# Linear cross-attention and low-rank feed-forward block over 16 batch pairs

A Trainium2 kernel in raw Bass, and a series of changes to it. Each change is traced through the code, then its result is given.

The kernel handles two batches at a time, 16 pairs in all, with each engine running its own program in one block. `steps` runs `step(p, par)` for `p` from -1 to 15; within a step eight slots `u` interleave the key softmax of pair `p + 1`, the query softmax of pair `p`, and the output, normalisation and feed-forward work of pairs `p - 1` to `p - 3`, and a tail on each engine drains the last pairs. Weight preparation, including the scaled `Vh_sb` with its parts `Vh_hi` and `Vh_lo` and the product built by `w_eff`, is threaded through the first steps. The eight PSUM banks are shared by name between stages, and SBUF tensors are single or indexed by pair or slot. Cross-engine order is kept by explicit semaphore counts, which are waited for by value.

## The inputs

The reference program's inputs, by name, type and shape:

~~~text
x: float32 [32, 64, 512]
ctx_4096: float32 [32, 64, 512]
L0_xattn_Wq: float32 [512, 64]
L0_xattn_Wk: float32 [512, 64]
L0_xattn_Wv: float32 [512, 64]
L0_xattn_Wo: float32 [64, 512]
L0_xattn_bo: float32 [64]
L0_xattn_g: float32 [1, 64, 1]
L0_ffn_U_top: float32 [512, 64]
L0_ffn_S_top: float32 [64]
L0_ffn_Vh_top: float32 [64, 512]
L0_ffn_U_tail: float32 [512, 448]
L0_ffn_S_tail: float32 [448]
L0_ffn_Vh_tail: float32 [448, 512]
L0_ffn_U_tail_r: float32 [512, 4]
L0_ffn_S_tail_r: float32 [4]
L0_ffn_Vh_tail_r: float32 [4, 512]
L0_ffn_alpha: float32 [64]
L0_ffn_beta: float32 [64]
L0_ffn_D: float32 [4]
L0_ffn_R: float32 [4, 4]
L0_ffn_bias: float32 [512]
~~~

## The kernel

This version passes the check below.

~~~python
from contextlib import ExitStack
import concourse.bass as bass
from concourse import mybir
ALU = mybir.AluOpType
ACT = mybir.ActivationFunctionType
AX = mybir.AxisListType
F32 = mybir.dt.float32
F32R = mybir.dt.float32r
P = 128
BATCH, C, N = 32, 64, 512
HEADS, DH = 8, 64
HID = HEADS * DH
PAIRS = BATCH // 2
TILES = HID // P
CHUNKS = N // P
U = 2 * TILES
R_TOP, R_INT = 64, 4
R_TAIL = N - R_TOP
SCALE = float(DH) ** -0.5
LN_EPS = 1e-5
NORM_EPS = 1e-12
BANK = 512
N_PREP = 15
DVE_SHIFT = (1, 2)
def xattn_ffn(nc, x, ctx, Wq, Wk, Wv, Wo, bo, g, U_top, S_top, Vh_top, U_tail, S_tail, Vh_tail,
              U_tail_r, S_tail_r, Vh_tail_r, alpha, beta, D, R, bias, out):
    es = ExitStack()
    with es:
        def sb(name, shape, dt=F32):
            return es.enter_context(nc.sbuf_tensor(name, shape, dt))
        def sem(name):
            return es.enter_context(nc.semaphore(name))
        def bank(name):
            return es.enter_context(nc.psum_tensor(name, [P, BANK], F32))
        ps_kl = bank("ps_kl")
        ps_ql = bank("ps_ql")
        ps_kt = bank("ps_kt")
        ps_qt = bank("ps_qt")
        ps_m = bank("ps_m")
        ps_o = bank("ps_o")
        ps_x0 = bank("ps_x0")
        ps_x1 = bank("ps_x1")
        prep_banks = 2 * [ps_o, ps_ql, ps_qt, ps_x0] + [ps_o, ps_ql, ps_qt] + [ps_o, ps_x0, ps_o, ps_o]
        ident = sb("ident", [P, P])
        ident_r = sb("ident_r", [P, P], F32R)
        batch_of = sb("batch_of", [P, 2])
        minus_half = sb("minus_half", [P, 2 * CHUNKS])
        U_sb = sb("U_sb", [P, 4, N])
        Ur_sb = sb("Ur_sb", [P, 4, R_INT])
        UT_hi = sb("UT_hi", [P, 4, N], F32R)
        UT_lo = sb("UT_lo", [P, 4, N], F32R)
        Vh_sb = sb("Vh_sb", [P, 4, N])
        Vh_hi = sb("Vh_hi", [P, 4, N], F32R)
        Vh_lo = sb("Vh_lo", [P, 4, N], F32R)
        Vhr_sb = sb("Vhr_sb", [R_INT, N])
        R_sb = sb("R_sb", [R_INT, R_INT])
        s_col = sb("s_col", [P, 4])
        head_col = sb("head_col", [R_TOP, 4])
        tail_col = sb("tail_col", [R_INT, 3])
        BmT = sb("BmT", [R_INT, N])
        RBmT = sb("RBmT", [R_INT, N])
        Wff_hi = sb("Wff_hi", [P, 4, N], F32R)
        Wff_lo = sb("Wff_lo", [P, 4, N], F32R)
        Wq_dup = sb("Wq_dup", [P, TILES, 2 * C])
        Wk_dup = sb("Wk_dup", [P, TILES, 2 * C])
        WqT_hi = sb("WqT_hi", [P, HID], F32R)
        WqT_lo = sb("WqT_lo", [P, HID], F32R)
        WkT_hi = sb("WkT_hi", [P, HID], F32R)
        WkT_lo = sb("WkT_lo", [P, HID], F32R)
        Wv_sb = sb("Wv_sb", [P, TILES, C])
        Wo_sb = sb("Wo_sb", [C, HID])
        WoT = sb("WoT", [P, TILES, C])
        VO = sb("VO", [P, HEADS, 2, C])
        g_col = sb("g_col", [P, 1])
        g8 = sb("g8", [P, 1])
        bo_col = sb("bo_col", [P, 1])
        bias_bc = sb("bias_bc", [P, N])
        xin = sb("xin", [P, N])
        cin = sb("cin", [P, N])
        xres = sb("xres", [P, N])
        xhat = sb("xhat", [P, N])
        x_hi = sb("x_hi", [P, N], F32R)
        x_lo = sb("x_lo", [P, N], F32R)
        c_hi = sb("c_hi", [P, N], F32R)
        c_lo = sb("c_lo", [P, N], F32R)
        xs = [sb(f"xs{i}", [P, 2, N], F32R) for i in range(2)]
        cs = [sb(f"cs{i}", [P, 2, N], F32R) for i in range(2)]
        ctxT = [sb(f"ctxT{i}", [P, CHUNKS, P]) for i in range(2)]
        st1 = sb("st1", [P, 6])
        mv1 = sb("mv1", [P, 2])
        var1 = sb("var1", [P, 1])
        rstd1 = sb("rstd1", [P, 1])
        nm_k = sb("nm_k", [P, U])
        sum_k = [sb(f"sum_k{i}", [P, TILES, 2]) for i in range(2)]
        rk = sb("rk", [P, TILES, 2])
        ek = [sb(f"ek{i}", [P, N]) for i in range(2)]
        ekT = [sb(f"ekT{i}", [P, CHUNKS, P]) for i in range(4)]
        nm_q = [sb(f"nm_q{i}", [P, HEADS], F32R) for i in range(2)]
        eq = [sb(f"eq{i}", [P, HEADS, DH]) for i in range(4)]
        sum_q = [sb(f"sum_q{i}", [P, HEADS]) for i in range(4)]
        rq = [sb(f"rq{i}", [P, HEADS]) for i in range(4)]
        qn = [sb(f"qn{i}", [P, HEADS, DH]) for i in range(4)]
        qT = [sb(f"qT{i}", [P, TILES, P]) for i in range(8)]
        M_sb = sb("M_sb", [P, HID])
        G_sb = [sb(f"G_sb{i}", [P, TILES, 2, C]) for i in range(2)]
        o_sb = sb("o_sb", [P, N])
        o_sq = sb("o_sq", [P, N])
        ssq_c = sb("ssq_c", [P, CHUNKS, 2])
        rnorm = sb("rnorm", [P, CHUNKS, 2])
        on_sb = sb("on_sb", [P, N])
        x1 = sb("x1", [P, N])
        x1b = sb("x1b", [P, N])
        st2 = sb("st2", [P, 6])
        mv2 = sb("mv2", [P, 2])
        var2 = sb("var2", [P, 1])
        rstd2 = sb("rstd2", [P, 1])
        x1hat = sb("x1hat", [P, N])
        zT_hi = sb("zT_hi", [P, 4, P], F32R)
        zT_lo = sb("zT_lo", [P, 4, P], F32R)
        y = sb("y", [P, N])
        wk_in = sem("wk_in")
        wq_in = sem("wq_in")
        wo_in = sem("wo_in")
        wv_in = sem("wv_in")
        u_in = sem("u_in")
        s_in = sem("s_in")
        v_in = sem("v_in")
        r_in = sem("r_in")
        b_in = sem("b_in")
        vh_s, vh_hi, vh_lo = sem("vh_s"), sem("vh_hi"), sem("vh_lo")
        const_a = sem("const_a")
        prep_col = sem("prep_col")
        prep_mm = sem("prep_mm")
        prep_sb = sem("prep_sb")
        prep_hi = sem("prep_hi")
        xin_in, cin_in, xres_in = sem("xin_in"), sem("cin_in"), sem("xres_in")
        x_mv, x_var, x_rs, x_hat = sem("x_mv"), sem("x_var"), sem("x_rs"), sem("x_hat")
        x_hi_ok, x_lo_ok, c_hi_ok, c_lo_ok = sem("x_hi_ok"), sem("x_lo_ok"), sem("c_hi_ok"), sem("c_lo_ok")
        xs_in, cs_in = sem("xs_in"), sem("cs_in")
        k_logits, k_max, k_exp = sem("k_logits"), sem("k_max"), sem("k_exp")
        k_tr, k_trsb = sem("k_tr"), sem("k_trsb")
        ctx_tr, ctx_trsb = sem("ctx_tr"), sem("ctx_trsb")
        m_done, m_sb, rk_ok = sem("m_done"), sem("m_sb"), sem("rk_ok")
        g_done, g_sb = sem("g_done"), sem("g_sb")
        q_logits, q_max, q_shift, q_exp = sem("q_logits"), sem("q_max"), sem("q_shift"), sem("q_exp")
        q_sum, q_rec, q_norm, q_tr, q_trsb = sem("q_sum"), sem("q_rec"), sem("q_norm"), sem("q_tr"), sem("q_trsb")
        o_done, o_ok, sq_ok, ssq_done = sem("o_done"), sem("o_ok"), sem("sq_ok"), sem("ssq_done")
        ssq_ok, rn_ok, rn_bc = sem("ssq_ok"), sem("rn_ok"), sem("rn_bc")
        on_ok, x1_ok, x1b_ok = sem("on_ok"), sem("x1_ok"), sem("x1b_ok")
        z_mv, z_var, z_rs, z_ok = sem("z_mv"), sem("z_var"), sem("z_rs"), sem("z_ok")
        z_tr, z_hi, z_lo = sem("z_tr"), sem("z_hi"), sem("z_lo")
        ffn_done, y_ok, y_out = sem("ffn_done"), sem("y_ok"), sem("y_out")
        x_d = x.rearrange("(q b) c n -> q (b c) n", b=2)
        ctx_d = ctx.rearrange("(q b) c n -> q (b c) n", b=2)
        out_d = out.rearrange("(q b) c n -> q (b c) n", b=2)
        def wait(eng, s, value):
            if isinstance(value, int) and value <= 0:
                return
            eng.wait_ge(s, value)
        def upto(count, last=PAIRS):
            return min(count, last) if isinstance(count, int) else count
        def on(q):
            return not isinstance(q, int) or 0 <= q < PAIRS
        def steps(eng, step):
            for p in range(-1, 3):
                step(p, p % 2)
            with eng.Fori(1, PAIRS // 2 - 2) as i:
                step(2 * i + 1, 1)
                step(2 * i + 2, 0)
            for p in range(PAIRS - 3, PAIRS):
                step(p, p % 2)
        Y, Z, L = PAIRS - 3, PAIRS - 2, PAIRS - 1
        first_runs = {(-1, 0): (3, 4), (-1, 1): (5,), (-1, 2): (6, 7), (-1, 3): (8, 9), (-1, 4): (10,)}
        w_eff_runs = {(-1, 5): (0, 0), (-1, 6): (0, 1), (-1, 7): (1, 0), (0, 0): (1, 1),
                      (0, 1): (2, 0), (0, 2): (2, 1), (0, 4): (3, 0), (0, 5): (3, 1)}
        block = es.enter_context(nc.Block())
        U_LOADS, S_LOADS, V_LOADS, R_LOADS, B_LOADS = 2, 9, 3, 3, 5
        @block.sync
        def _(sp):
            def load(dst, src, s):
                sp.dma_start(dst, src).then_inc(s, 16)
            def col(v):
                return v.rearrange("(n a) -> n a", a=1)
            def load_cin(q):
                wait(sp, c_lo_ok, q)
                wait(sp, c_hi_ok, q)
                wait(sp, ctx_tr, q)
                sp.dma_start(cin[:], ctx_d[q]).then_inc(cin_in, 16)
            def load_xin(q):
                wait(sp, x_hat, q)
                sp.dma_start(xin[:], x_d[q]).then_inc(xin_in, 16)
            def stack(q, par, hi, lo, hi_ok, lo_ok, dst, landed):
                wait(sp, hi_ok, q + 1)
                wait(sp, lo_ok, q + 1)
                for b in range(2):
                    sp.dma_start(dst[par][0:C, b, :].bitcast(F32), hi[b * C:(b + 1) * C, :].bitcast(F32)).then_inc(landed, 16)
                    sp.dma_start(dst[par][C:P, b, :].bitcast(F32), lo[b * C:(b + 1) * C, :].bitcast(F32)).then_inc(landed, 16)
            def load_twice(dst, src, s):
                for d in range(2):
                    load(dst[:, :, d * C:(d + 1) * C], src.rearrange("(t p) c -> p t c", p=P), s)
            load(cin[:], ctx_d[0], cin_in)
            load_twice(Wk_dup, Wk, wk_in)
            load(xin[:], x_d[0], xin_in)
            load_twice(Wq_dup, Wq, wq_in)
            load(Wo_sb[:], Wo, wo_in)
            stack(0, 0, c_hi, c_lo, c_hi_ok, c_lo_ok, cs, cs_in)
            load(Wv_sb[:], Wv.rearrange("(t p) c -> p t c", p=P), wv_in)
            load(U_sb[:, :, 0:R_TOP], U_top.rearrange("(t p) r -> p t r", p=P), u_in)
            load(U_sb[:, :, R_TOP:N], U_tail.rearrange("(t p) r -> p t r", p=P), u_in)
            load(head_col[:, 0:1], col(S_top), s_in)
            load(head_col[:, 1:2], col(alpha), s_in)
            load(head_col[:, 2:3], col(beta), s_in)
            load(s_col[R_TOP:P, 0:1], col(S_tail[0:P - R_TOP]), s_in)
            for t in range(1, 4):
                load(s_col[:, t:t + 1], col(S_tail[t * P - R_TOP:(t + 1) * P - R_TOP]), s_in)
            load(tail_col[:, 0:1], col(S_tail_r), s_in)
            load(tail_col[:, 1:2], col(D), s_in)
            load(Vh_sb[0:R_TOP, 0, :], Vh_top, v_in)
            load(Vh_sb[R_TOP:P, 0, :], Vh_tail[0:P - R_TOP, :], v_in)
            load(Vh_sb[:, 1:4, :], Vh_tail[P - R_TOP:R_TAIL, :].rearrange("(t p) i -> p t i", p=P), v_in)
            load(Ur_sb[:], U_tail_r.rearrange("(t p) r -> p t r", p=P), r_in)
            load(R_sb[:], R, r_in)
            load(Vhr_sb[:], Vh_tail_r, r_in)
            for b in range(2):
                load(bo_col[b * C:(b + 1) * C, :], col(bo), b_in)
                load(g_col[b * C:(b + 1) * C, :], g[0], b_in)
            load(bias_bc[:], bias.rearrange("(a n) -> a n", a=1).to_broadcast([P, N]), b_in)
            def step(p, par):
                if on(p + 2):
                    load_cin(p + 2)
                    load_xin(p + 2)
                if on(p + 1):
                    stack(p + 1, 1 - par, x_hi, x_lo, x_hi_ok, x_lo_ok, xs, xs_in)
                if on(p + 2):
                    stack(p + 2, par, c_hi, c_lo, c_hi_ok, c_lo_ok, cs, cs_in)
                if on(p - 3):
                    store(p - 3)
                if on(p - 1):
                    load_xres(p - 1)
            def store(q):
                sp.wait_ge(y_ok, q + 1)
                sp.dma_start(out_d[q], y[:]).then_inc(y_out, 16)
            def load_xres(q):
                wait(sp, x1_ok, q)
                sp.dma_start(xres[:], x_d[q]).then_inc(xres_in, 16)
            steps(sp, step)
            load_xres(L)
            store(Y)
            store(Z)
            store(L)
            sp.wait_ge(y_out, 16 * PAIRS)
        @block.gpsimd
        def _(pool):
            pool.memset(ident[:], 0.0).then_inc(const_a, 1)
            pool.memset(batch_of[:], 0.0).then_inc(const_a, 1)
            pool.memset(minus_half[:], -0.5).then_inc(const_a, 1)
            pool.wait_ge(const_a, 3)
            pool.affine_select(out=ident[:], in_=ident[:], compare_op=ALU.not_equal, fill=1.0, base=0,
                               pattern=[[-1, P]], channel_multiplier=1).then_inc(const_a, 1)
            for b in range(2):
                pool.wait_ge(const_a, 4 + b)
                pool.memset(batch_of[b * C:(b + 1) * C, b:b + 1], 1.0).then_inc(const_a, 1)
            pool.wait_ge(const_a, 6)
            def c_low(q):
                pool.wait_ge(c_hi_ok, q + 1)
                wait(pool, cs_in, 64 * q)
                pool.tensor_tensor(c_lo[:], cin[:], c_hi[:], ALU.subtract).then_inc(c_lo_ok, 1)
            def x_low(q):
                pool.wait_ge(x_hi_ok, q + 1)
                wait(pool, xs_in, 64 * q)
                pool.tensor_tensor(x_lo[:], xhat[:], x_hi[:], ALU.subtract).then_inc(x_lo_ok, 1)
            c_low(0)
            def x_rstd(q):
                pool.wait_ge(x_var, q + 1)
                pool.tensor_tensor(rstd1[:], var1[:], minus_half[:, 0:1], ALU.pow).then_inc(x_rs, 1)
            def norm(q, u):
                v = U * q + u
                pool.wait_ge(q_rec, v + 1)
                wait(pool, q_tr, v - 3)
                pool.tensor_tensor(qn[u % 4][:], eq[u % 4][:], rq[u % 4][:].unsqueeze(2).to_broadcast([P, HEADS, DH]),
                                   ALU.mult).then_inc(q_norm, 1)
            def norm_pow(q):
                pool.wait_ge(ssq_ok, q + 1)
                pool.tensor_tensor(rnorm[:], ssq_c[:], minus_half[:].rearrange("p (j b) -> p j b", b=2),
                                   ALU.pow).then_inc(rn_ok, 1)
            def z_rstd(q):
                pool.wait_ge(z_var, q + 1)
                pool.tensor_tensor(rstd2[:], var2[:], minus_half[:, 0:1], ALU.pow).then_inc(z_rs, 1)
            def x1_bias(q):
                pool.wait_ge(x1_ok, q + 1)
                wait(pool, y_ok, q)
                pool.tensor_tensor(x1b[:], x1[:], bias_bc[:], ALU.add).then_inc(x1b_ok, 1)
            def o_square(q):
                pool.wait_ge(o_ok, q + 1)
                wait(pool, ssq_done, q)
                pool.tensor_tensor(o_sq[:], o_sb[:], o_sb[:], ALU.mult).then_inc(sq_ok, 1)
            def step(p, par):
                for u in range(U):
                    if u > 0 and on(p):
                        norm(p, u - 1)
                    if u == 0 and on(p - 1):
                        norm(p - 1, U - 1)
                    if u == 0 and on(p + 1):
                        x_rstd(p + 1)
                    if u == 1 and on(p - 2):
                        norm_pow(p - 2)
                    if u == 2 and on(p + 1):
                        x_low(p + 1)
                    if u == 3 and on(p + 2) and on(p):
                        c_low(p + 2)
                    if u == 4 and on(p - 2):
                        z_rstd(p - 2)
                    if u == 6 and on(p - 2):
                        x1_bias(p - 2)
                    if u == 7 and on(p - 1):
                        o_square(p - 1)
                    if isinstance(p, int) and p == -1 and u in (3, 4):
                        for k in (2 * u - 6, 2 * u - 5):
                            pool.wait_ge(vh_hi, k + 1)
                            pool.tensor_tensor(Vh_lo[:, k, :], Vh_sb[:, k, :], Vh_hi[:, k, :],
                                               ALU.subtract).then_inc(vh_lo, 1)
                if isinstance(p, int) and p == -1:
                    c_low(1)
                if isinstance(p, int) and p == 0:
                    pool.wait_ge(b_in, 16 * B_LOADS)
            steps(pool, step)
            norm(L, U - 1)
            norm_pow(Z)
            x1_bias(Z)
            z_rstd(Z)
            norm_pow(L)
            z_rstd(L)
            x1_bias(L)
        @block.tensor
        def _(pe):
            def prep(n):
                run, landed, loads, needs = prep_runs[n]
                pe.wait_ge(landed, 16 * loads)
                before = [m + 1 for m in range(n) if prep_banks[m] is prep_banks[n]]
                wait(pe, prep_sb, max([needs] + before))
                run(prep_banks[n]).then_inc(prep_mm, 1)
            def transposes(tiles):
                def run(ps):
                    at = 0
                    for src, rows, cols in tiles:
                        last = pe.transpose(ps[0:cols, at:at + rows], src, ident[0:rows, 0:rows])
                        at += rows
                    return last
                return run
            def wo_wv(half):
                def run(ps):
                    r = slice(half * DH, (half + 1) * DH)
                    for b in range(2):
                        for t in range(TILES):
                            last = pe.matmul(ps[b * C:(b + 1) * C, t * C:(t + 1) * C], Wv_sb[r, t, :], WoT[r, t, :],
                                             start=True, stop=True)
                    return last
                return run
            def w_eff(i, half):
                n = N_PREP - 4 + i
                ps = prep_banks[n]
                if half == 0:
                    wait(pe, prep_sb, max(m + 1 for m in range(n) if prep_banks[m] is ps))
                for k in (2 * half, 2 * half + 1):
                    pe.wait_ge(vh_lo, k + 1)
                    pe.wait_ge(prep_sb, 6 + k)
                    for v, w in ((Vh_hi, UT_hi), (Vh_lo, UT_hi), (Vh_hi, UT_lo)):
                        pe.matmul(ps[:], v[:, k, i * P:(i + 1) * P], w[:, k, :], start=(k == 0 and v is Vh_hi and w is UT_hi),
                                  stop=False)
                if half:
                    pe.wait_ge(prep_sb, 11)
                    pe.matmul(ps[:], Vhr_sb[:, i * P:(i + 1) * P], RBmT[:], start=False, stop=True).then_inc(prep_mm, 1)
            prep_runs = [
                (transposes([(Wk_dup[:, t, :], P, P) for t in range(TILES)]), wk_in, 2, 0),
                (transposes([(Wq_dup[:, t, :], P, P) for t in range(TILES)]), wq_in, 2, 0),
                (transposes([(Wo_sb[:, t * P:(t + 1) * P], C, P) for t in range(TILES)]), wo_in, 1, 0),
                (wo_wv(0), wv_in, 1, 3),
                (wo_wv(1), wv_in, 1, 3),
                *[(transposes([(U_sb[:, t, k * P:(k + 1) * P], P, P) for t in range(4)]), u_in, U_LOADS, 0)
                  for k in range(4)],
                (transposes([(Ur_sb[:, t, :], P, R_INT) for t in range(4)]), r_in, R_LOADS, 0),
                (lambda ps: pe.matmul(ps[0:R_INT, :], R_sb[:], BmT[:], start=True, stop=True), r_in, R_LOADS, 10),
            ]
            assert len(prep_runs) == N_PREP - 4
            pe.wait_ge(const_a, 6)
            for n in range(3):
                prep(n)
            pe.wait_ge(prep_sb, 1)
            def k_front(q, u, par):
                t, b = u // 2, u % 2
                v = U * q + u
                if u == 0:
                    pe.wait_ge(cs_in, 64 * (q + 1))
                wait(pe, k_exp, v)
                for w in (WkT_hi, WkT_lo):
                    last = pe.matmul(ps_kl[:], w[:, t * P:(t + 1) * P], cs[par][:, b, :],
                                     start=(w is WkT_hi), stop=(w is WkT_lo))
                last.then_inc(k_logits, 1)
            def k_back(q, u):
                v = U * q + u
                pe.wait_ge(k_exp, v + 1)
                wait(pe, k_trsb, v)
                for j in range(CHUNKS):
                    last = pe.transpose(ps_kt[:, j * P:(j + 1) * P], ek[u % 2][:, j * P:(j + 1) * P], ident[:])
                last.then_inc(k_tr, 1)
            def k_product(q, t, half, par):
                if half == 0:
                    pe.wait_ge(k_trsb, U * q + 2 * t + 2)
                    if t == 0:
                        pe.wait_ge(ctx_trsb, q + 1)
                        wait(pe, m_sb, q)
                for j in (2 * half, 2 * half + 1):
                    for b in range(2):
                        last = pe.matmul(ps_m[b * C:(b + 1) * C, t * P:(t + 1) * P],
                                         ctxT[par][:, j, b * C:(b + 1) * C], ekT[(2 * t + b) % 4][:, j, :],
                                         start=(j == 0), stop=(j == CHUNKS - 1))
                if half:
                    last.then_inc(m_done, 1)
            def ctx_transpose(q):
                pe.wait_ge(cin_in, 16 * (q + 1))
                wait(pe, z_lo, q - 3)
                wait(pe, ctx_trsb, q)
                for j in range(CHUNKS):
                    last = pe.transpose(ps_x1[:, j * P:(j + 1) * P], cin[:, j * P:(j + 1) * P], ident[:])
                last.then_inc(ctx_tr, 1)
            def g_product(q):
                pe.wait_ge(m_sb, q + 1)
                wait(pe, g_sb, q)
                wait(pe, y_ok, q - 2)
                for t in range(TILES):
                    for s in range(2):
                        at = t * P + s * DH
                        last = pe.matmul(ps_x0[s * DH:(s + 1) * DH, t * P:(t + 1) * P], M_sb[:, at:at + DH],
                                         VO[:, 2 * t + s, :, :], start=True, stop=True)
                last.then_inc(g_done, 1)
            def q_front(q, u, par):
                j, b = u // 2, u % 2
                v = U * q + u
                if u == 0:
                    pe.wait_ge(xs_in, 64 * (q + 1))
                wait(pe, q_exp, v)
                for w in (WqT_hi, WqT_lo):
                    last = pe.matmul(ps_ql[:], xs[par][:, b, j * P:(j + 1) * P], w[:],
                                     start=(w is WqT_hi), stop=(w is WqT_lo))
                last.then_inc(q_logits, 1)
            def q_sub(q, u):
                pe.wait_ge(q_max, U * q + u + 1)
                pe.matmul(ps_ql[:], ident_r[:], nm_q[u % 2][:].unsqueeze(2).to_broadcast([P, HEADS, DH]),
                          start=False, stop=True, skip_group_check=True).then_inc(q_shift, 1)
            def q_back(q, u):
                v = U * q + u
                pe.wait_ge(q_norm, v + 1)
                wait(pe, q_trsb, v)
                for t in range(TILES):
                    last = pe.transpose(ps_qt[:, t * P:(t + 1) * P], qn[u % 4][:, 2 * t:2 * t + 2, :], ident[:])
                last.then_inc(q_tr, 1)
            def o_product(q, j, half, par):
                if half == 0:
                    pe.wait_ge(q_trsb, U * q + 2 * j + 2)
                    if j == 0:
                        pe.wait_ge(g_sb, q + 1)
                        wait(pe, o_ok, q)
                for t in (2 * half, 2 * half + 1):
                    for b in range(2):
                        last = pe.matmul(ps_o[b * C:(b + 1) * C, j * P:(j + 1) * P], G_sb[par][:, t, b, :],
                                         qT[2 * j + b][:, t, :], start=(t == 0), stop=(t == TILES - 1))
                if half:
                    last.then_inc(o_done, 1)
            def ssq(q, ps=ps_x1):
                pe.wait_ge(sq_ok, q + 1)
                if ps is ps_x1:
                    pe.wait_ge(ctx_trsb, upto(q + 4))
                    wait(pe, z_lo, q)
                for j in range(CHUNKS):
                    last = pe.matmul(ps[:, 2 * j:2 * j + 2], o_sq[:, j * P:(j + 1) * P], batch_of[:],
                                     start=True, stop=True)
                last.then_inc(ssq_done, 1)
            def norm_rows(q, ps=ps_x1):
                pe.wait_ge(rn_ok, q + 1)
                for j in range(CHUNKS):
                    for b in range(2):
                        last = pe.matmul(ps[b * C:(b + 1) * C, j * P:(j + 1) * P],
                                         rnorm[:, j, b:b + 1].to_broadcast([P, C]), ident[:], start=True, stop=True)
                last.then_inc(rn_bc, 1)
            def z_transpose(q, ps=ps_x1):
                pe.wait_ge(z_ok, q + 1)
                for i in range(4):
                    last = pe.transpose(ps[:, i * P:(i + 1) * P], x1hat[:, i * P:(i + 1) * P], ident[:])
                last.then_inc(z_tr, 1)
            def ffn(q, half, ps=ps_x0):
                if half == 0:
                    pe.wait_ge(z_lo, q + 1)
                    if ps is ps_x0:
                        pe.wait_ge(g_sb, upto(q + 3))
                        wait(pe, y_ok, q)
                for i in (2 * half, 2 * half + 1):
                    for z, w in ((zT_hi, Wff_hi), (zT_lo, Wff_hi), (zT_hi, Wff_lo)):
                        last = pe.matmul(ps[:], z[:, i, :], w[:, i, :], start=(i == 0 and z is zT_hi and w is Wff_hi),
                                         stop=(i == 3 and w is Wff_lo))
                if half:
                    last.then_inc(ffn_done, 1)
            def step(p, par):
                for u in range(U):
                    if u == 1 and on(p - 2):
                        ssq(p - 2)
                    if on(p):
                        q_front(p, u, par)
                    if on(p + 1):
                        k_front(p + 1, u, 1 - par)
                    if u > 0 and on(p + 1):
                        k_back(p + 1, u - 1)
                    if u == 0 and on(p):
                        k_back(p, U - 1)
                    if u == 0 and on(p + 1):
                        ctx_transpose(p + 1)
                    if u == 6 and on(p - 2):
                        z_transpose(p - 2)
                    if u > 1 and on(p):
                        q_back(p, u - 2)
                    if u < 2 and on(p - 1):
                        q_back(p - 1, U - 2 + u)
                    if on(p) and on(p + 1) and u not in DVE_SHIFT:
                        q_sub(p, u)
                    if u in (1, 2) and on(p - 3):
                        ffn(p - 3, u - 1)
                    if u >= 3 and on(p + 1):
                        k_product(p + 1, (u - 3) // 2, (u - 3) % 2, 1 - par)
                    if u < 3 and on(p):
                        k_product(p, (u + 5) // 2, (u + 5) % 2, par)
                    if u == 7 and on(p):
                        if isinstance(p, int) and p == 0:
                            pe.wait_ge(prep_sb, N_PREP)
                        o_product(p, 0, 0, par)
                    if u < 7 and on(p - 1):
                        o_product(p - 1, (u + 1) // 2, (u + 1) % 2, 1 - par)
                    if on(p) and not on(p + 1) and u not in DVE_SHIFT:
                        q_sub(p, u)
                    if u == 4 and on(p):
                        if isinstance(p, int) and p == 0:
                            pe.wait_ge(prep_sb, 13)
                        g_product(p)
                    if u == 2 and on(p - 2):
                        norm_rows(p - 2)
                    if isinstance(p, int):
                        for n in first_runs.get((p, u), ()):
                            prep(n)
                        if (p, u) in w_eff_runs:
                            w_eff(*w_eff_runs[p, u])
                if isinstance(p, int) and p == -1:
                    pe.wait_ge(prep_sb, N_PREP - 4)
            steps(pe, step)
            ffn(Y, 0)
            q_back(L, U - 2)
            o_product(L, 0, 1, L % 2)
            o_product(L, 1, 0, L % 2)
            o_product(L, 1, 1, L % 2)
            ssq(Z)
            q_back(L, U - 1)
            ffn(Y, 1)
            o_product(L, 2, 0, L % 2)
            o_product(L, 2, 1, L % 2)
            norm_rows(Z)
            o_product(L, 3, 0, L % 2)
            o_product(L, 3, 1, L % 2)
            ssq(L, ps_kl)
            z_transpose(Z)
            norm_rows(L, ps_kl)
            ffn(Z, 0)
            ffn(Z, 1)
            z_transpose(L, ps_kt)
            ffn(L, 0, ps_m)
            ffn(L, 1, ps_m)
        @block.scalar
        def _(act):
            def k_exponent(q, u, par):
                t, b = u // 2, u % 2
                v = U * q + u
                act.wait_ge(k_max, v + 1)
                wait(act, k_tr, v - 1)
                if u == 0:
                    wait(act, rk_ok, q - 1)
                act.activation(ek[u % 2][:], ps_kl[:], ACT.Exp, bias=nm_k[:, u:u + 1],
                               accum_out=sum_k[par][:, t, b:b + 1]).then_inc(k_exp, 1)
            def k_copy(q, u):
                v = U * q + u
                act.wait_ge(k_tr, v + 1)
                wait(act, m_done, 4 * q + u // 2 - 1)
                act.activation(ekT[u % 4][:], ps_kt[:], ACT.Copy).then_inc(k_trsb, 1)
            def q_exponent(q, u):
                v = U * q + u
                act.wait_ge(q_shift, v + 1)
                wait(act, q_norm, v - 3)
                act.activation(eq[u % 4][:], eq[u % 4][:] if u in DVE_SHIFT else ps_ql[:], ACT.Exp).then_inc(q_exp, 1)
            def q_copy(q, u):
                v = U * q + u
                act.wait_ge(q_tr, v + 1)
                wait(act, o_done, 4 * (q - 1) + u // 2 + 1)
                act.activation(qT[u][:], ps_qt[:], ACT.Copy).then_inc(q_trsb, 1)
            def o_bias(q):
                act.wait_ge(o_done, 4 * (q + 1))
                wait(act, on_ok, q)
                wait(act, sq_ok, q)
                act.activation(o_sb[:], ps_o[:], ACT.Identity, bias=bo_col[:]).then_inc(o_ok, 1)
            def z_high(q, ps=ps_x1):
                act.wait_ge(z_tr, q + 1)
                wait(act, ffn_done, q)
                act.activation(zT_hi[:], ps[:], ACT.Copy).then_inc(z_hi, 1)
            def step(p, par):
                for u in range(U):
                    if u == 7 and on(p - 1):
                        o_bias(p - 1)
                    if u > 0 and on(p + 1):
                        k_copy(p + 1, u - 1)
                    if u == 0 and on(p):
                        k_copy(p, U - 1)
                    if u == 0 and on(p + 1):
                        act.wait_ge(ctx_tr, p + 2)
                        wait(act, m_done, 4 * p)
                        act.activation(ctxT[1 - par][:], ps_x1[:], ACT.Copy).then_inc(ctx_trsb, 1)
                    if on(p):
                        q_exponent(p, u)
                    if on(p + 1):
                        k_exponent(p + 1, u, 1 - par)
                    if u > 1 and on(p):
                        q_copy(p, u - 2)
                    if u < 2 and on(p - 1):
                        q_copy(p - 1, U - 2 + u)
                    if u == 6 and on(p - 2):
                        z_high(p - 2)
                    if isinstance(p, int) and p == -1 and u in (2, 3):
                        act.wait_ge(v_in, 16 * V_LOADS)
                        act.wait_ge(prep_col, 7)
                        for k in (2 * u - 4, 2 * u - 3):
                            act.activation(Vh_sb[:, k, :], Vh_sb[:, k, :], ACT.Copy, scale=s_col[:, k:k + 1])\
                               .then_inc(vh_s, 1)
                            act.wait_ge(vh_s, k + 1)
                            act.activation(Vh_hi[:, k, :], Vh_sb[:, k, :], ACT.Copy).then_inc(vh_hi, 1)
                if isinstance(p, int) and p == 0:
                    act.wait_ge(b_in, 16 * B_LOADS)
            steps(act, step)
            q_copy(L, U - 2)
            q_copy(L, U - 1)
            o_bias(L)
            act.wait_ge(o_ok, L + 1)
            act.wait_ge(ssq_done, L)
            act.activation(o_sq[:], o_sb[:], ACT.Square).then_inc(sq_ok, 1)
            z_high(Z)
            z_high(L, ps_kt)
        @block.vector
        def _(dve):
            def c_high(q):
                dve.wait_ge(cin_in, 16 * (q + 1))
                wait(dve, cs_in, 64 * q)
                dve.tensor_copy(c_hi[:], cin[:]).then_inc(c_hi_ok, 1)
            def x_stats(q):
                dve.wait_ge(xin_in, 16 * (q + 1))
                dve.bn_stats(st1[:], xin[:])
                dve.drain()
                dve.bn_aggr(mv1[:], st1[:]).then_inc(x_mv, 1)
                dve.wait_ge(x_mv, q + 1)
                dve.tensor_scalar(var1[:], mv1[:, 1:2], LN_EPS, None, ALU.add).then_inc(x_var, 1)
            def x_normal(q):
                dve.wait_ge(x_rs, q + 1)
                wait(dve, x_lo_ok, q)
                dve.tensor_scalar(xhat[:], xin[:], mv1[:, 0:1], rstd1[:], ALU.subtract, ALU.mult).then_inc(x_hat, 1)
            def x_high(q):
                dve.wait_ge(x_hat, q + 1)
                wait(dve, xs_in, 64 * q)
                dve.tensor_copy(x_hi[:], xhat[:]).then_inc(x_hi_ok, 1)
            n_hi = [0]
            def split(ps, hi, lo):
                dve.tensor_copy(hi, ps).then_inc(prep_hi, 1)
                n_hi[0] += 1
                dve.wait_ge(prep_hi, n_hi[0])
                return dve.tensor_tensor(lo, ps, hi, ALU.subtract)
            def prep(n):
                dve.wait_ge(prep_mm, n + 1)
                prep_runs[n](prep_banks[n]).then_inc(prep_sb, 1)
            def vo_block(ps, half):
                for b in range(2):
                    r = slice(b * C, (b + 1) * C)
                    last = dve.tensor_scalar(VO[:].rearrange("p (t s) a o -> p t s a o", s=2)[r, :, half, b, :],
                                             ps[r, 0:TILES * C].rearrange("p (t o) -> p t o", t=TILES),
                                             SCALE, None, ALU.mult)
                return last
            prep_runs = [
                lambda ps: split(ps[:], WkT_hi[:], WkT_lo[:]),
                lambda ps: split(ps[:], WqT_hi[:], WqT_lo[:]),
                lambda ps: dve.tensor_copy(WoT[:], ps[:, 0:TILES * C].rearrange("p (t o) -> p t o", t=TILES)),
                lambda ps: vo_block(ps, 0),
                lambda ps: vo_block(ps, 1),
                *[lambda ps, k=k: split(ps[:], UT_hi[:, k, :], UT_lo[:, k, :]) for k in range(4)],
                lambda ps: dve.tensor_scalar(BmT[:], ps[0:R_INT, :], tail_col[:, 1:2], None, ALU.mult),
                lambda ps: dve.tensor_copy(RBmT[:], ps[0:R_INT, :]),
                *[lambda ps, i=i: split(ps[:], Wff_hi[:, i, :], Wff_lo[:, i, :]) for i in range(4)],
            ]
            def scale_columns():
                dve.wait_ge(s_in, 16 * S_LOADS)
                dve.tensor_tensor(head_col[:, 3:4], head_col[:, 0:1], head_col[:, 1:2], ALU.mult).then_inc(prep_col, 1)
                dve.wait_ge(prep_col, 3)
                dve.tensor_tensor(head_col[:, 1:2], head_col[:, 3:4], head_col[:, 2:3], ALU.add).then_inc(prep_col, 1)
                dve.wait_ge(prep_col, 4)
                dve.tensor_scalar(s_col[0:R_TOP, 0:1], head_col[:, 1:2], 0.0, None, ALU.max).then_inc(prep_col, 1)
                dve.tensor_scalar(tail_col[:, 2:3], tail_col[:, 1:2], 0.0, None, ALU.max).then_inc(prep_col, 1)
                dve.wait_ge(prep_col, 6)
                dve.tensor_tensor(tail_col[:, 1:2], tail_col[:, 0:1], tail_col[:, 2:3], ALU.mult).then_inc(prep_col, 1)
                dve.wait_ge(prep_col, 7)
            dve.memset(VO[:], 0.0).then_inc(prep_col, 1)
            c_high(0)
            dve.wait_ge(const_a, 4)
            dve.tensor_copy(ident_r[:], ident[:]).then_inc(prep_col, 1)
            dve.wait_ge(prep_col, 2)
            for n in range(3):
                prep(n)
            def k_maximum(q, u):
                dve.wait_ge(k_logits, U * q + u + 1)
                dve.tensor_reduce(nm_k[:, u:u + 1], ps_kl[:], AX.X, ALU.max, negate=True).then_inc(k_max, 1)
            def q_maximum(q, u):
                dve.wait_ge(q_logits, U * q + u + 1)
                dve.tensor_reduce(nm_q[u % 2][:], ps_ql[:].rearrange("p (h d) -> p h d", h=HEADS), AX.X, ALU.max,
                                  negate=True).then_inc(q_max, 1)
                if u in DVE_SHIFT:
                    dve.wait_ge(q_max, U * q + u + 1)
                    wait(dve, q_norm, U * q + u - 3)
                    dve.tensor_tensor(eq[u % 4][:], ps_ql[:].rearrange("p (h d) -> p h d", h=HEADS),
                                      nm_q[u % 2][:].bitcast(F32).unsqueeze(2).to_broadcast([P, HEADS, DH]),
                                      ALU.add).then_inc(q_shift, 1)
            def q_total(q, u):
                v = U * q + u
                dve.wait_ge(q_exp, v + 1)
                dve.tensor_reduce(sum_q[u % 4][:], eq[u % 4][:], AX.X, ALU.add).then_inc(q_sum, 1)
                dve.wait_ge(q_sum, v + 1)
                dve.reciprocal(rq[u % 4][:], sum_q[u % 4][:]).then_inc(q_rec, 1)
            def ssq_clamp(q, ps=ps_x1):
                dve.wait_ge(ssq_done, q + 1)
                dve.tensor_scalar(ssq_c[:], ps[:, 0:2 * CHUNKS].rearrange("p (j b) -> p j b", b=2),
                                  NORM_EPS ** 2, None, ALU.max).then_inc(ssq_ok, 1)
            def o_normal(q, ps=ps_x1):
                dve.wait_ge(rn_bc, q + 1)
                dve.tensor_tensor(on_sb[:], ps[:], o_sb[:], ALU.mult).then_inc(on_ok, 1)
            def residual(q):
                dve.wait_ge(on_ok, q + 1)
                dve.wait_ge(xres_in, 16 * (q + 1))
                wait(dve, x1b_ok, q)
                dve.scalar_tensor_tensor(out=x1[:], in0=on_sb[:], scalar=g8[:], in1=xres[:], op0=ALU.mult,
                                         op1=ALU.add).then_inc(x1_ok, 1)
                dve.wait_ge(x1_ok, q + 1)
                dve.bn_stats(st2[:], x1[:])
                dve.drain()
                dve.bn_aggr(mv2[:], st2[:]).then_inc(z_mv, 1)
                dve.wait_ge(z_mv, q + 1)
                dve.tensor_scalar(var2[:], mv2[:, 1:2], LN_EPS, None, ALU.add).then_inc(z_var, 1)
            def z_normal(q):
                dve.wait_ge(z_rs, q + 1)
                dve.tensor_scalar(x1hat[:], x1[:], mv2[:, 0:1], rstd2[:], ALU.subtract, ALU.mult).then_inc(z_ok, 1)
            def z_low(q, ps=ps_x1):
                dve.wait_ge(z_hi, q + 1)
                dve.tensor_tensor(zT_lo[:], ps[:].rearrange("p (i s) -> p i s", i=4), zT_hi[:],
                                  ALU.subtract).then_inc(z_lo, 1)
            def y_sum(q, ps=ps_x0):
                dve.wait_ge(ffn_done, q + 1)
                dve.wait_ge(x1b_ok, q + 1)
                wait(dve, y_out, 16 * q)
                dve.tensor_tensor(y[:], ps[:], x1b[:], ALU.add).then_inc(y_ok, 1)
            def step(p, par):
                for u in range(U):
                    if on(p):
                        q_maximum(p, u)
                    if on(p + 1):
                        k_maximum(p + 1, u)
                    if isinstance(p, int):
                        slot = (p, u - 1) if u else (p - 1, U - 1)
                        for n in first_runs.get(slot, ()):
                            prep(n)
                        if slot == (-1, 1):
                            scale_columns()
                        if w_eff_runs.get(slot, (0, 0))[1]:
                            prep(N_PREP - 4 + w_eff_runs[slot][0])
                    if u > 0 and on(p):
                        q_total(p, u - 1)
                    if u == 0 and on(p - 1):
                        q_total(p - 1, U - 1)
                    if u == 0 and on(p + 1):
                        x_stats(p + 1)
                    if u == 1 and on(p - 2):
                        ssq_clamp(p - 2)
                    if u == 1 and on(p + 1):
                        x_normal(p + 1)
                        x_high(p + 1)
                    if u == 2 and on(p + 2) and on(p):
                        c_high(p + 2)
                    if u == 2 and on(p):
                        dve.wait_ge(m_done, 4 * (p + 1))
                        dve.tensor_copy(M_sb[:], ps_m[:]).then_inc(m_sb, 1)
                        dve.reciprocal(rk[:], sum_k[par][:]).then_inc(rk_ok, 1)
                    if u == 3 and on(p - 3):
                        y_sum(p - 3)
                    if u == 3 and on(p - 2):
                        o_normal(p - 2)
                    if u == 4 and on(p - 2):
                        residual(p - 2)
                    if u == 5 and on(p):
                        dve.wait_ge(rk_ok, p + 1)
                        dve.wait_ge(g_done, p + 1)
                        wait(dve, o_done, 4 * (p - 1))
                        dve.tensor_tensor(G_sb[par][:], ps_x0[:].rearrange("p (t b o) -> p t b o", t=TILES, b=2),
                                          rk[:].unsqueeze(3).to_broadcast([P, TILES, 2, C]), ALU.mult).then_inc(g_sb, 1)
                    if u == 5 and on(p - 2):
                        z_normal(p - 2)
                    if u == 7 and on(p - 2):
                        z_low(p - 2)
                    if isinstance(p, int) and p == -1 and u == 5:
                        c_high(1)
                if isinstance(p, int) and p == 0:
                    dve.wait_ge(b_in, 16 * B_LOADS)
                    dve.tensor_scalar(g8[:], g_col[:], float(C) ** 0.5, None, ALU.mult).then_inc(prep_col, 1)
                    dve.wait_ge(prep_col, 8)
            steps(dve, step)
            q_total(L, U - 1)
            ssq_clamp(Z)
            y_sum(Y)
            o_normal(Z)
            residual(Z)
            z_normal(Z)
            ssq_clamp(L, ps_kl)
            z_low(Z)
            o_normal(L, ps_kl)
            residual(L)
            z_normal(L)
            y_sum(Z)
            z_low(L, ps_kt)
            y_sum(L, ps_m)
_INS = ['x', 'ctx_4096', 'L0_xattn_Wq', 'L0_xattn_Wk', 'L0_xattn_Wv', 'L0_xattn_Wo', 'L0_xattn_bo', 'L0_xattn_g',
        'L0_ffn_U_top', 'L0_ffn_S_top', 'L0_ffn_Vh_top', 'L0_ffn_U_tail', 'L0_ffn_S_tail', 'L0_ffn_Vh_tail',
        'L0_ffn_U_tail_r', 'L0_ffn_S_tail_r', 'L0_ffn_Vh_tail_r', 'L0_ffn_alpha', 'L0_ffn_beta', 'L0_ffn_D',
        'L0_ffn_R', 'L0_ffn_bias']
_OUTS = [((32, 64, 512), 'float32')]
def kernel(**inputs):
    import numpy as _np
    import concourse.bacc as _bacc
    from concourse import mybir as _mybir
    from concourse.bass_utils import run_bass_kernel_spmd as _run
    nc = _bacc.Bacc("TRN2", target_bir_lowering=False, num_devices=1)
    arrays, args = {}, []
    for name in _INS:
        a = _np.ascontiguousarray(inputs[name])
        arrays[f"in_{name}_dram"] = a
        args.append(nc.dram_tensor(f"in_{name}_dram", a.shape, _mybir.dt.from_np(a.dtype), kind="ExternalInput").ap())
    for i, (shape, dtype) in enumerate(_OUTS):
        dt = _mybir.dt.from_np(_np.dtype(dtype))
        args.append(nc.dram_tensor(f"out_{i}_dram", shape, dt, kind="ExternalOutput").ap())
    xattn_ffn(nc, *args)
    r = _run(nc, [arrays], core_ids=[0])
    got = tuple(r.results[0][f"out_{i}_dram"] for i in range(len(_OUTS)))
    return got[0]
~~~

## The check

Each version is built for the chip and then run in the instruction-level simulator with its race detector on. The run must end, and the outputs must be finite and agree with the reference within bounds. A version can fail by a data race (a PSUM bank conflict among them), a semaphore race, a deadlock, NaN or inf, wrong values, a read of memory that it has not written, or a refusal by the build. The simulator fills memory that was never written with NaN and refuses most reads of bytes that still belong to an earlier tile.

## Change 1, to the kernel above

~~~diff
--- before.py
+++ after.py
@@ -314,11 +314,11 @@
                         x1_bias(p - 2)
                     if u == 7 and on(p - 1):
                         o_square(p - 1)
-                    if isinstance(p, int) and p == -1 and u in (3, 4):
-                        for k in (2 * u - 6, 2 * u - 5):
-                            pool.wait_ge(vh_hi, k + 1)
-                            pool.tensor_tensor(Vh_lo[:, k, :], Vh_sb[:, k, :], Vh_hi[:, k, :],
-                                               ALU.subtract).then_inc(vh_lo, 1)
+                    if isinstance(p, int) and p == -1 and 2 <= u < 6:
+                        k = u - 2
+                        pool.wait_ge(vh_hi, k + 1)
+                        pool.tensor_tensor(Vh_lo[:, k, :], Vh_sb[:, k, :], Vh_hi[:, k, :],
+                                           ALU.subtract).then_inc(vh_lo, 1)
                 if isinstance(p, int) and p == -1:
                     c_low(1)
                 if isinstance(p, int) and p == 0:
@@ -513,32 +513,30 @@
                         k_back(p, U - 1)
                     if u == 0 and on(p + 1):
                         ctx_transpose(p + 1)
+                    if on(p):
+                        q_sub(p, u)
+                    if u >= 3 and on(p + 1):
+                        k_product(p + 1, (u - 3) // 2, (u - 3) % 2, 1 - par)
+                    if u < 3 and on(p):
+                        k_product(p, (u + 5) // 2, (u + 5) % 2, par)
                     if u == 6 and on(p - 2):
                         z_transpose(p - 2)
                     if u > 1 and on(p):
                         q_back(p, u - 2)
                     if u < 2 and on(p - 1):
                         q_back(p - 1, U - 2 + u)
-                    if on(p) and on(p + 1) and u not in DVE_SHIFT:
-                        q_sub(p, u)
                     if u in (1, 2) and on(p - 3):
                         ffn(p - 3, u - 1)
-                    if u >= 3 and on(p + 1):
-                        k_product(p + 1, (u - 3) // 2, (u - 3) % 2, 1 - par)
-                    if u < 3 and on(p):
-                        k_product(p, (u + 5) // 2, (u + 5) % 2, par)
+                    if u == 4 and on(p):
+                        if isinstance(p, int) and p == 0:
+                            pe.wait_ge(prep_sb, 13)
+                        g_product(p)
                     if u == 7 and on(p):
                         if isinstance(p, int) and p == 0:
                             pe.wait_ge(prep_sb, N_PREP)
                         o_product(p, 0, 0, par)
                     if u < 7 and on(p - 1):
                         o_product(p - 1, (u + 1) // 2, (u + 1) % 2, 1 - par)
-                    if on(p) and not on(p + 1) and u not in DVE_SHIFT:
-                        q_sub(p, u)
-                    if u == 4 and on(p):
-                        if isinstance(p, int) and p == 0:
-                            pe.wait_ge(prep_sb, 13)
-                        g_product(p)
                     if u == 2 and on(p - 2):
                         norm_rows(p - 2)
                     if isinstance(p, int):
@@ -549,8 +547,10 @@
                 if isinstance(p, int) and p == -1:
                     pe.wait_ge(prep_sb, N_PREP - 4)
             steps(pe, step)
+            q_back(L, U - 2)
+            ssq(Z)
             ffn(Y, 0)
-            q_back(L, U - 2)
+            ffn(Y, 1)
             o_product(L, 0, 1, L % 2)
             o_product(L, 1, 0, L % 2)
             o_product(L, 1, 1, L % 2)
@@ -627,14 +627,13 @@
                         q_copy(p - 1, U - 2 + u)
                     if u == 6 and on(p - 2):
                         z_high(p - 2)
-                    if isinstance(p, int) and p == -1 and u in (2, 3):
+                    if isinstance(p, int) and p == -1 and 2 <= u < 6:
+                        k = u - 2
                         act.wait_ge(v_in, 16 * V_LOADS)
                         act.wait_ge(prep_col, 7)
-                        for k in (2 * u - 4, 2 * u - 3):
-                            act.activation(Vh_sb[:, k, :], Vh_sb[:, k, :], ACT.Copy, scale=s_col[:, k:k + 1])\
-                               .then_inc(vh_s, 1)
-                            act.wait_ge(vh_s, k + 1)
-                            act.activation(Vh_hi[:, k, :], Vh_sb[:, k, :], ACT.Copy).then_inc(vh_hi, 1)
+                        act.activation(Vh_sb[:, k, :], Vh_sb[:, k, :], ACT.Copy, scale=s_col[:, k:k + 1]).then_inc(vh_s, 1)
+                        act.wait_ge(vh_s, k + 1)
+                        act.activation(Vh_hi[:, k, :], Vh_sb[:, k, :], ACT.Copy).then_inc(vh_hi, 1)
                 if isinstance(p, int) and p == 0:
                     act.wait_ge(b_in, 16 * B_LOADS)
             steps(act, step)
~~~

The change issues the Vh scaling, `Vh_hi` and `Vh_lo` work one block per `u`, reorders PE calls in `step` with `q_sub` under `on(p)` alone, and puts `ssq(Z)` and `ffn(Y, 1)` early in PE's tail. Two things are to be checked: whether each `u`, including those in `DVE_SHIFT`, raises `q_shift` exactly once, and whether PE's whole tail raises `ssq_done` and `ffn_done` once per pair.

In `step`, PE calls `q_sub(p, u)` under `on(p)` alone, so also for `u` 1 and 2. `q_sub(0, 1)` waits for `q_max` at 8·0 + 1 + 1 = 2, then writes all 512 columns of `ps_ql` on 128 partitions. On the vector engine `q_maximum(0, 1)` raises `q_max` to 2, waits for 2 because `u in DVE_SHIFT`, and its `tensor_tensor` reads the same `ps_ql` and raises `q_shift`. One count releases both, and no line orders the write against that read. The Trainium skill's page "PSUM — Partial Sum Buffer" states that two engines on one bank and quadrant at once collide, reads included. `q_shift` also rises twice for this slot.

PE's tail holds a second fault. `step` gives `ssq` for pairs 0 to 13 and `ffn` for 0 to 12. The tail now has `ssq(Z)` twice and `ffn(Y, 1)` twice, so `ssq_done` and `ffn_done` each get 17 increments for 16 pairs. That lies after step 15; the bank conflict comes first, in pair 0 at `u` 1.

Verdict: it fails with a data race.

Result: the version failed with a data race.

~~~text
PsumBankConflict: PSUM bank conflict (core 0): PE WRITE(ps_ql) and the earlier DVE READ(ps_ql) both use PSUM bank 1, partitions 0-31, and nothing orders them: the earlier instruction is DVE instruction #50 and engine PE is only synchronized with DVE instructions through #49. Two engines may not access one 2048-byte PSUM bank within the same 32-partition quadrant at the same time, reads included and whether or not their bytes overlap (here partitions 0-127 on DVE and 0-127 on PE): the bank is one single-ported RAM per partition and the hardware does not arbitrate. On trn2 the NEFF runs to completion and NRT reports TRAINIUM_NC_ERROR_TYPE_PSUM_COLLISION (NRT_EXEC_COMPLETED_WITH_ERR, code 1004), a colliding read can return corrupted data and a colliding Activation or DVE write is mostly dropped; measured for every pairing of a PE write, an Activation read or write and a DVE read or write in one block, clean across quadrants and across banks. Order the two with a semaphore wait, or put them on different banks. (neuron-cc's scheduler fences such pairs, in a pass concourse does not run; Tile serializes the accesses to each PSUM bank.)
[cut]
~~~

## Change 2, to the kernel above

~~~diff
--- before.py
+++ after.py
@@ -627,14 +627,13 @@
                         q_copy(p - 1, U - 2 + u)
                     if u == 6 and on(p - 2):
                         z_high(p - 2)
-                    if isinstance(p, int) and p == -1 and u in (2, 3):
+                    if isinstance(p, int) and p == -1 and 2 <= u < 6:
+                        k = u - 2
                         act.wait_ge(v_in, 16 * V_LOADS)
                         act.wait_ge(prep_col, 7)
-                        for k in (2 * u - 4, 2 * u - 3):
-                            act.activation(Vh_sb[:, k, :], Vh_sb[:, k, :], ACT.Copy, scale=s_col[:, k:k + 1])\
-                               .then_inc(vh_s, 1)
-                            act.wait_ge(vh_s, k + 1)
-                            act.activation(Vh_hi[:, k, :], Vh_sb[:, k, :], ACT.Copy).then_inc(vh_hi, 1)
+                        act.activation(Vh_sb[:, k, :], Vh_sb[:, k, :], ACT.Copy, scale=s_col[:, k:k + 1]).then_inc(vh_s, 1)
+                        act.wait_ge(vh_s, k + 1)
+                        act.activation(Vh_hi[:, k, :], Vh_sb[:, k, :], ACT.Copy).then_inc(vh_hi, 1)
                 if isinstance(p, int) and p == 0:
                     act.wait_ge(b_in, 16 * B_LOADS)
             steps(act, step)
~~~

The change makes the scalar engine scale `Vh_sb` and write `Vh_hi` one block per `u` from 2 to 5, instead of two blocks at `u` 2 and 3. Two things are to be checked: whether Pool's `vh_hi` waits at `u` 3 and 4 can be met without a cycle through `w_eff`'s `vh_lo` waits, and whether every `Vh_hi` block is copied from its scaled `Vh_sb` block.

In step -1 the scalar engine raises `vh_hi` to 1, 2, 3 and 4 at `u` 2, 3, 4 and 5, after that slot's `k_exponent`. Pool waits for 1 and 2 at `u` 3, for 3 and 4 at `u` 4. Scalar slot 5 needs `k_max` at 6, `k_tr` at 5 and `m_done` at 1. They come through `k_front(0, 5)`, `k_back(0, 4)` and `k_product(0, 0, 1)`, all issued on PE before `w_eff(0, 0)`, which ends PE's `u` 5. That call waits for `vh_lo` 1 and 2, which need `vh_hi` 2 from scalar slot 3 and Pool past `x_low(0)`, whose `x_hi_ok` comes from the vector engine's `u` 1. `w_eff(0, 1)`, at `u` 6, waits for 3 and 4, and by then scalar slot 5 has all its inputs. No cycle closes.

Each slot has `k = u - 2`, so blocks 0 to 3 are each handled once. The scaling raises `vh_s`, `act.wait_ge(vh_s, k + 1)` holds the copy until that scaling completes, and only then is `Vh_hi[:, k, :]` written. Ahead of it, `v_in` at 48 covers the three `Vh` loads, and `prep_col` at 7 follows the `s_col` write that raises it to 5.

Verdict: it passes the check.

Result: the version passed the check.

## Change 3, to the kernel above

~~~diff
--- before.py
+++ after.py
@@ -244,8 +244,8 @@
                 wait(sp, x1_ok, q)
                 sp.dma_start(xres[:], x_d[q]).then_inc(xres_in, 16)
             steps(sp, step)
+            store(Y)
             load_xres(L)
-            store(Y)
             store(Z)
             store(L)
             sp.wait_ge(y_out, 16 * PAIRS)
@@ -306,7 +306,7 @@
                         norm_pow(p - 2)
                     if u == 2 and on(p + 1):
                         x_low(p + 1)
-                    if u == 3 and on(p + 2) and on(p):
+                    if u == 3 and on(p + 2):
                         c_low(p + 2)
                     if u == 4 and on(p - 2):
                         z_rstd(p - 2)
@@ -319,8 +319,6 @@
                             pool.wait_ge(vh_hi, k + 1)
                             pool.tensor_tensor(Vh_lo[:, k, :], Vh_sb[:, k, :], Vh_hi[:, k, :],
                                                ALU.subtract).then_inc(vh_lo, 1)
-                if isinstance(p, int) and p == -1:
-                    c_low(1)
                 if isinstance(p, int) and p == 0:
                     pool.wait_ge(b_in, 16 * B_LOADS)
             steps(pool, step)
~~~

The change puts `store(Y)` before `load_xres(L)` in the sync tail, and issues `c_low(1)` at `u == 3` of Pool's first step instead of after that step. Two things are to be checked: whether `c_low(1)` can get `c_hi_ok` from `c_high(1)` without needing the later `Vh_lo` work, and whether `y_sum(Y)` can raise `y_ok` without needing the `xres` load for `L`.

At `p` = -1 and `u` 3, `on(p + 2)` is true, so Pool issues `c_low(1)` ahead of that slot's `Vh_lo` work; the call after the step is gone, so it runs once. It waits for `c_hi_ok` at 2 and `cs_in` at 64. `c_high(1)` stands at the vector engine's `u` 5, with `cin_in` at 32 from `load_cin(1)`, which needs `c_lo_ok`, `c_hi_ok` and `ctx_tr` at 1. Reaching it takes `k_front(0, 5)` and `prep(10)`. PE issues both before `w_eff(0, 0)`, its first `vh_lo` wait, and Pool's `x_rstd(0)` and `x_low(0)` are already past. `c_low(1)` is released and the `Vh_lo` work follows.

`y_sum(Y)` waits for `ffn_done` 14, `x1b_ok` 14 and `y_out` 208. Pair `Y` = 13 used its `xres` at step 15, `u` 4; stores 0 to 12 were issued within the steps. `residual(L)`, which waits for `xres_in` 256, stands after `y_sum(Y)` in the vector tail. PE's tail calls up to `ffn(Y, 1)` wait for nothing that `residual(L)` produces either. So `y_ok` reaches 14 and `store(Y)` issues. `load_xres(L)` then waits for `x1_ok` 15 from `residual(Z)`, fed by `load_xres(Z)` in step 15.

Verdict: it passes the check.

Result: the version passed the check.

## Change 4, to the kernel above

~~~diff
--- before.py
+++ after.py
@@ -314,11 +314,11 @@
                         x1_bias(p - 2)
                     if u == 7 and on(p - 1):
                         o_square(p - 1)
-                    if isinstance(p, int) and p == -1 and u in (3, 4):
-                        for k in (2 * u - 6, 2 * u - 5):
-                            pool.wait_ge(vh_hi, k + 1)
-                            pool.tensor_tensor(Vh_lo[:, k, :], Vh_sb[:, k, :], Vh_hi[:, k, :],
-                                               ALU.subtract).then_inc(vh_lo, 1)
+                    if isinstance(p, int) and p == -1 and 2 <= u < 6:
+                        k = u - 2
+                        pool.wait_ge(vh_hi, k + 1)
+                        pool.tensor_tensor(Vh_lo[:, k, :], Vh_sb[:, k, :], Vh_hi[:, k, :],
+                                           ALU.subtract).then_inc(vh_lo, 1)
                 if isinstance(p, int) and p == -1:
                     c_low(1)
                 if isinstance(p, int) and p == 0:
~~~

The change spreads Pool's four `Vh_lo` subtractions over `u` 2 to 5 of the first step, one each, leaving the scalar engine's `Vh_hi` schedule of two blocks at `u` 2 and 3. Two things are to be checked: whether the `vh_lo` counts that `w_eff` waits for can be reached without a cycle of waits, and whether each subtraction reads `Vh_sb` and `Vh_hi` only after both are final.

The scalar engine raises `vh_hi` to 1 and 2 at `u` 2 and to 3 and 4 at `u` 3 of step -1. Pool waits for 1, 2, 3, 4 at `u` 2, 3, 4, 5, never for a count made later than its own slot. Its only other wait in those slots is `x_hi_ok` at 1 in `x_low(0)`, raised at the vector engine's `u` 1. The scalar engine's `u` 2 and 3 need `prep_col` at 7, `v_in` at 48 and key work of slots up to 3, none of which waits for `vh_lo` or for Pool work after `u` 0. PE first waits for `vh_lo` in `w_eff(0, 0)` at `u` 5, for 1 and 2, then in `w_eff(0, 1)` at `u` 6, for 3 and 4. Four subtractions raise it to 4, so no cycle closes.

Block `k` of `Vh_sb` is scaled once, and `act.wait_ge(vh_s, k + 1)` separates that write from the copy into `Vh_hi[:, k, :]`, which raises `vh_hi`. The copies run in order of `k`, so a count of `k + 1` means both blocks are written. No later line writes either block, so each subtraction reads final data.

Verdict: it passes the check.

Result: the version passed the check.
